# A change to a kernel

A Trainium2 kernel in raw Bass. Each change is traced through the code before it is run; then its result is given, and at the end why.

## The inputs

From the reference program:

~~~python
kernel_name = 'mk_flamingo_gated_d2_seqx_r4_02cdb5'
~~~

The reference program's inputs, by name, type and shape:

~~~text
x: float32 [16, 256, 256]
ctx_1024: float32 [16, 256, 256]
mask_B_ik0: int32 [16]
g_xattn: float32 [2]
g_ffn: float32 [2]
L0_xattn_Wq: float32 [256, 256]
L0_xattn_Wk: float32 [256, 256]
L0_xattn_Wv: float32 [256, 256]
L0_xattn_bv: float32 [256]
L0_xattn_Wo: float32 [256, 256]
L0_xattn_bo: float32 [256]
L0_ffn_gate_w: float32 [8, 256]
L0_ffn_up_w: float32 [8, 256, 256]
L0_ffn_up_b: float32 [8, 256]
L0_ffn_down_w: float32 [8, 256, 256]
L0_ffn_down_b: float32 [8, 256]
L0_ffn_sh_up_w: float32 [256, 256]
L0_ffn_sh_up_b: float32 [256]
L0_ffn_sh_down_w: float32 [256, 256]
L0_ffn_sh_down_b: float32 [256]
L1_xattn_W_q: float32 [256, 256]
L1_xattn_W_k: float32 [256, 256]
L1_xattn_W_v: float32 [256, 256]
L1_xattn_W_o: float32 [256, 256]
L1_ffn_Wp: float32 [256, 256]
L1_ffn_sim_matrix: float32 [8, 256]
L1_ffn_temperature: float32 []
L1_ffn_W1: float32 [8, 256, 1024]
L1_ffn_b1: float32 [8, 1024]
L1_ffn_W2: float32 [8, 1024, 256]
L1_ffn_b2: float32 [8, 256]
~~~

## The kernel

This version passes the check below. Parts that the changes do not touch are left out, as marked.

~~~python
from contextlib import ExitStack, nullcontext
import concourse.bass as bass
from concourse import mybir
P = 128
F32 = mybir.dt.float32
F32R = mybir.dt.float32r
BF16 = mybir.dt.bfloat16
I32 = mybir.dt.int32
U32 = mybir.dt.uint32
ALU = mybir.AluOpType
ACT = mybir.ActivationFunctionType
AX_X = mybir.AxisListType.X
# ... lines 13 to 15 left out
class Step:
    def __init__(self, pair, off, count):
        self.pair, self.off, self.count = pair, off, count
    def at(self, d):
        return self.pair * 2 + (self.off + d)
    def half(self, d):
        return self.pair + (self.off + d) // 2
    def par(self, d):
        return (self.off + d) % 2
    def has(self, d):
        return not isinstance(self.pair, int) or 0 <= self.at(d) < self.count
# ... lines 27 to 41 left out
def need(eng, sem, value, base=0):
    if isinstance(value, int) and value <= 0:
        return
    eng.wait_ge(sem, value + base)
# ... lines 46 to 50 left out
class Resident:
    def __init__(self, nc, ctx, tokens, width):
        def sb(name, shape, dt):
            return ctx.enter_context(nc.sbuf_tensor(name, shape, dt))
# ... lines 55 to 57 left out
        self.rows_sent = [[ctx.enter_context(nc.semaphore(f"rows_sent{layer}{n}")) for n in range(2)] for layer in range(2)]
# ... lines 59 to 61 left out
def clear_semaphores(nc, ctx_sems):
    with nc.Block() as block:
        @block.gpsimd
        def _(pool):
            for s in ctx_sems:
                pool.sem_clear(s)
def setup_phase(nc, keep, g_xattn, g_ffn):
    with ExitStack() as ctx:
# ... lines 70 to 74 left out
        def _(sp):
            for n, g in enumerate((g_xattn, g_ffn)):
                row = g.rearrange("(a n) -> a n", a=1)
                sp.dma_start(gates[:, 2 * n:2 * n + 2], row.to_broadcast((P, 2))).then_inc(gates_loaded, 16)
        @block.scalar
        def _(act):
# ... lines 81 to 83 left out
        def _(pool):
# ... lines 85 to 91 left out
TS = 256
# ... lines 93 to 102 left out
class Routed:
    def __init__(self, nc, ctx, layer, tokens, D, F):
        tag = f"t{layer}_"
        def sb(name, shape, dt=F32):
            return ctx.enter_context(nc.sbuf_tensor(tag + name, shape, dt))
# ... lines 108 to 115 left out
class ExpertWeights:
    def __init__(self, nc, ctx, layer, D, F):
        tag = f"t{layer}_"
        def sb(name, shape, dt=F32):
            return ctx.enter_context(nc.sbuf_tensor(tag + name, shape, dt))
        def sem(name):
            s = ctx.enter_context(nc.semaphore(tag + name))
            self.all_sems.append(s)
            return s
# ... lines 125 to 133 left out
    def load_first(self, eng, up_w, down_w, down_b):
# ... lines 135 to 137 left out
        eng.dma_start(self.down_bias[:], row.to_broadcast((P,) + tuple(down_b.shape))).then_inc(self.bias_loaded, 16)
def layer_phase(nc, keep, routed, layer, x_in, ctx_in, lens, weights, biases, F, up_b, gate, shared, load_experts, xs, x_acc):
    B, S, D = ctx_in.shape
    H, HD = 16, D // 16
    KC, TC = D // P, S // P
    causal = soft = layer == 0
    scale = HD ** -0.5
    PAIRS = ((0, 0), (1, 0), (2, 0), (0, 1), (1, 1), (0, 2))
    STACK = HD * len(PAIRS)
# ... lines 147 to 152 stand in the diff
    NP = 2 * GH
    PAD = VW - HD
    gate_col = layer
# ... lines 156 to 158 left out
    R = region_rows(tokens)
# ... lines 160 to 162 left out
    GW = E if soft else D + E
    J = tokens // TS
    all_sems = []
    with ExitStack() as ctx:
        def sb(name, shape, dt=F32):
            return ctx.enter_context(nc.sbuf_tensor(f"a{layer}_" + name, shape, dt))
        def pair(name, shape, dt=F32):
            return [sb(f"{name}{n}", shape, dt) for n in range(2)]
        def rsb(name, shape, dt=F32):
            return ctx.enter_context(nc.sbuf_tensor(f"r{layer}_" + name, shape, dt))
        def sem(name):
            s = ctx.enter_context(nc.semaphore(f"a{layer}_" + name))
            all_sems.append(s)
            return s
        def sems(name):
            return [sem(f"{name}{n}") for n in range(2)]
        def rsem(name):
            s = ctx.enter_context(nc.semaphore(f"r{layer}_" + name))
# ... lines 181 to 184 left out
        assert HH * HD == P
        ctx_rows = pair("ctx_rows", [P, TC, D])
        xn = pair("xn", [P, TC, D])
        xn_t = [pair(f"xn_t{n}_", [P, KC, S], F32R) for n in range(2)]
        ctx_t = [pair(f"ctx_t{n}_", [P, KC, S], F32R) for n in range(2)]
# ... lines 190 to 195 left out
        qk = sb("qk", [P, 2 * KC, S])
        rest = sb("rest", [P, 2 * KC, S])
        parts = pair("parts", [P, 2 * KC, 3, S], BF16)
        q_stack = pair("q_stack", [P, H, S], BF16)
        k_stack = pair("k_stack", [P, H, S], BF16)
# ... lines 201 to 209 stand in the diff
        den_recip = sb("den_recip", [P, KC, S])
        heads_t = pair("heads_t", [P, KC, S])
        if causal:
            mask_st = sb("mask_st", [P, 2, P], BF16)
            mask_ts = sb("mask_ts", [P, 2, P], BF16)
            bv_rows = sb("bv_rows", [P, KC, GH, 2, HD])
            bv_cols = sb("bv_cols", [P, KC, P])
            bo_rows = sb("bo_rows", [P, D])
        else:
            lens_i = sb("lens_i", [P, B], I32)
            lens_f = sb("lens_f", [P, B])
            iota_t = sb("iota_t", [P, S])
            neg_col = sb("neg_col", [P, 1])
            valid = sb("valid", [P, S])
            mask_row = pair("mask_row", [P, S], BF16)
# ... lines 225 to 297 left out
        stage = [ctx.enter_context(nc.psum_tensor(f"a{layer}_stage{n}", [P, 512], F32)) for n in range(2)]
# ... lines 299 to 310 left out
        bo_gated = sem("bo_gated")
# ... lines 312 to 332 left out
        k_done = sem("k_done")
        v_done = sem("v_done")
        q_ready = sem("q_ready")
        k_ready = sem("k_ready")
        v_ready = sem("v_ready")
        valid_done = sem("valid_done")
# ... lines 339 to 341 left out
        parts_ready = sem("parts_ready")
        stacked = [sems(f"stacked_half{n}_") for n in range(2)]
# ... lines 344 to 351 stand in the diff
        max_stacked = [sems(f"max_stacked_half{half}_") for half in range(2)]
        scores_t_done = sem("scores_t_done")
        probs_ready = sem("probs_ready")
        pv_done = sem("pv_done")
# ... lines 356 to 394 left out
        rows_sent = keep.rows_sent[layer]
        table_step = rsem("table_step")
        x_stored = rsem("x_stored")
        if soft:
# ... lines 399 to 407 left out
        N_CONSTS = 2 if causal else 1
        N_READY = 8
# ... lines 410 to 415 stand in the diff
        def stage_view(n):
            return stage[n % 2][:].rearrange("p (c h d) -> p c d h", c=KC * KC, d=HD) if n < 2 else stage[n % 2][:]
        def x_rows(b):
            at = b * TC
            return keep.x[:, at:at + TC, :] if isinstance(b, int) else keep.x[:, bass.ds(at, TC), :]
        block = ctx.enter_context(nc.Block())
        @block.sync
        def _(sp):
# ... lines 424 to 428 left out
            if causal:
                bv, bo = biases
                sp.dma_start(ctx_rows[1][:, 0], bv.rearrange("(a d) -> a d", a=1).to_broadcast((P, D))).then_inc(consts_loaded, 16)
                sp.dma_start(bo_rows[:], bo.rearrange("(a d) -> a d", a=1).to_broadcast((P, D))).then_inc(consts_loaded, 16)
            else:
                sp.dma_start(lens_i[:], lens.rearrange("(a n) -> a n", a=1).to_broadcast((P, B))).then_inc(consts_loaded, 16)
            sp.dma_start(up_b_rows[:], up_b.rearrange("e (c p) -> (e c) p", p=P)).then_inc(r_loaded, 16)
            if soft:
# ... lines 437 to 441 left out
                sp.dma_start(sh_down_bias[:], sh_down_b.rearrange("(a d) -> a d", a=1).to_broadcast((P, D))).then_inc(r_loaded, 16)
            else:
# ... lines 444 to 446 left out
                sp.dma_start(temp[:], temperature.rearrange("(a d) -> a d", a=1).to_broadcast((P, 1))).then_inc(r_loaded, 16)
            sp.wait_ge(consts_ready, N_READY)
            if causal:
                sp.wait_ge(bv_spread, 1)
            def store_x(i):
                b = i.at(-2) if soft else i.at(-1)
                sp.wait_ge(sh_added if soft else x_updated, b + 1)
                sp.dma_start(acc_tiles[b], x_rows(b)).then_inc(x_stored, 16)
            def step(i):
                if i.has(5):
                    need(sp, stats_done, i.at(3) + 1)
                    sp.dma_start(x_rows(i.at(5)), x_tiles[i.at(5)]).then_inc(x_loaded[i.par(5)], 16)
                if i.has(4):
                    need(sp, ctx_turned, i.at(2) + 1)
                    sp.dma_start(ctx_rows[i.par(4)][:], ctx_tiles[i.at(4)]).then_inc(ctx_loaded[i.par(4)], 16)
                if i.has(2):
                    p = i.par(2)
                    need(sp, parts_ready, i.at(2) + 1)
                    for half in range(2):
                        need(sp, scores_t_done, i.at(0) * H + HH * (half + 1))
                        hs = slice(half * HH, half * HH + HH)
                        at = 0
                        for q, k in PAIRS:
                            sp.dma_start(q_stack[p][at:at + HD, hs, :], parts[p][:, half, q, :]).then_inc(stacked[half][p], 16)
# ... lines 471 to 476 stand in the diff
                    store_x(i)
            pipeline(sp, step, B, FIRST, LAST, HEAD, TAIL)
# ... lines 479 to 486 left out
        def _(pool):
            for n in range(2):
                nc.gpsimd.memset(q_stack[n][STACK:P, :, :], 1.0).then_inc(ones_filled, 1)
# ... lines 490 to 492 left out
            if causal:
# ... lines 494 to 504 left out
            else:
                nc.gpsimd.iota(iota_t[:], pattern=[[1, S]], base=0, channel_multiplier=0,
                               allow_small_or_imprecise_dtypes=True).then_inc(consts_step, 1)
                nc.gpsimd.memset(neg_col[:], NEG_LO).then_inc(consts_step, 1)
                pool.wait_ge(consts_step, 3)
                nc.gpsimd.memset(neg_col[STACK:STACK + 1, :], NEG_HI).then_inc(consts_step, 1)
                pool.wait_ge(consts_step, 4)
            nc.gpsimd.memset(var_eps[:], 1.0).then_inc(consts_ready, 1)
            def rstd_of(b):
# ... lines 514 to 517 left out
                if causal:
                    pool.wait_ge(xn_ready, b + 1)
                    if isinstance(b, int) and b == 0:
                        pool.wait_ge(bo_gated, 1)
                    nc.gpsimd.tensor_tensor(x_rows(b), x_rows(b), bo_rows[:].unsqueeze(1).to_broadcast((P, TC, D)), ALU.add).then_inc(x_biased, 1)
# ... lines 523 to 537 left out
            nc.gpsimd.affine_select(out=before16[:], in_=before16[:], compare_op=ALU.is_gt, fill=0.0, base=0,
                                    pattern=[[1, P]], channel_multiplier=-1).then_inc(r_consts_step, 1)
            nc.gpsimd.iota(pad_rows[:, :, D + 1], pattern=[[P, TT]], base=tokens, channel_multiplier=1,
# ... lines 541 to 546 stand in the diff
                pool.wait_ge(sim_step, 2)
                nc.gpsimd.tensor_tensor(sim_rnorm[:], sim_ss_min[:], minus_half[0:E, 0:1], ALU.pow).then_inc(sim_step, 1)
            def route_rstd(i):
# ... lines 550 to 558 left out
            def bias_x(i):
                b = i.at(-1)
                pool.wait_ge(r_xn_ready, b + 1)
# ... lines 562 to 567 stand in the diff
                pool.wait_ge(rows_copied, b + 1)
                for k in range(2):
                    for c in range(TC):
                        pool.indirect_dma_start(out=xs, out_offset=bass.IndirectOffsetOnAxis(ap=slot[p][:, k, c:c + 1], axis=0),
                                                in_=rows[p][:, k, c, :], in_offset=None).then_inc(rows_sent[p], 16)
            def step(i):
                if i.has(2):
                    b, p = i.at(2), i.par(2)
                    pool.wait_ge(part_hi, b + 1)
                    nc.gpsimd.tensor_tensor(rest[:], qk[:], parts[p][:, :, 0, :], ALU.subtract).then_inc(part_rest, 1)
                if not soft and i.has(-2):
                    invert_norm(i)
                if i.has(2):
                    b, p = i.at(2), i.par(2)
                    pool.wait_ge(part_mid, b + 1)
                    nc.gpsimd.tensor_tensor(parts[p][:, :, 2, :], rest[:], parts[p][:, :, 1, :], ALU.subtract).then_inc(parts_ready, 1)
                if i.has(-1):
                    route_rstd(i)
                    if soft:
# ... lines 587 to 592 stand in the diff
            for n in range(2):
                pool.wait_ge(rows_sent[n], 16 * 2 * TC * B // 2)
        @block.vector
        def _(dve):
            for n in range(2):
                nc.vector.memset(v_pad[n][:], 0.0).then_inc(consts_ready, 1)
                nc.vector.memset(k_stack[n][STACK:P, :, :], 1.0).then_inc(consts_ready, 1)
            for at, value in ((0, 0.0), (PAD, 1.0), (PAD + HD, 0.0)):
                nc.vector.memset(ones_pad[:, at:at + HD], value).then_inc(consts_ready, 1)
            dve.wait_ge(consts_ready, N_READY)
            dve.wait_ge(consts_loaded, 16 * N_CONSTS)
            if causal:
                for m in range(KC):
                    src = ctx_rows[1][:, 0, m * P:(m + 1) * P].rearrange("p (half n d) -> p half n d", half=2, d=HD)
                    for half in range(2):
                        last = nc.vector.tensor_copy(bv_rows[:, m, :, half, :], src[:, half])
                last.then_inc(bv_spread, 1)
            else:
                nc.vector.tensor_copy(lens_f[:], lens_i[:]).then_inc(bo_gated, 1)
                dve.wait_ge(bo_gated, 1)
# ... lines 613 to 629 left out
            for c in range(KC):
                for m in range(KC):
                    src = w_rows[:, 3, c, m * P:(m + 1) * P].rearrange("p (half n d) -> p half n d", half=2, d=HD)
# ... lines 633 to 635 left out
            for n in range(3):
                dve.wait_ge(w_hi_done, n + 1)
                nc.vector.tensor_tensor(w_view(w_t[1], n), stage_view(n), w_view(w_t[0], n).bitcast(F32), ALU.subtract).then_inc(w_ready, 1)
# ... lines 639 to 642 left out
            if causal:
# ... lines 644 to 646 left out
                nc.vector.tensor_scalar(bo_rows[:], bo_rows[:], keep.tanh_gates[:, gate_col:gate_col + 1], None, ALU.mult).then_inc(bo_gated, 1)
            dve.wait_ge(r_consts_ready, 1)
            dve.wait_ge(r_loaded, 16 * N_LOADS)
            if soft:
                nc.vector.tensor_scalar(sh_down[:], sh_down[:], 0.5, None, ALU.mult)
                nc.vector.tensor_scalar(sh_down_bias[:], sh_down_bias[:], keep.tanh_gates[:, ffn_gate_col:ffn_gate_col + 1], None,
                                        ALU.mult).then_inc(prep_done, 1)
            else:
                dve.wait_ge(sim_step, 3)
                nc.vector.tensor_scalar(sim_unit[:], sim_rows[:], sim_rnorm[:, 0:1], None, ALU.mult).then_inc(sim_step, 1)
                nc.vector.reciprocal(temp_recip[:], temp[:]).then_inc(prep_done, 1)
                dve.wait_ge(prep_done, 1)
# ... lines 659 to 675 stand in the diff
                dve.wait_ge(pv_done, b * GROUPS + (m + 1) * 2)
                nc.vector.reciprocal(den_recip[:, m, cols], pv[m][:, S + part * P:S + part * P + P]).then_inc(recip_done, 1)
            def divide(i, d, m):
                b, p = i.at(d), i.par(d)
                need(dve, o_done, b - 1)
                dve.wait_ge(recip_done, (b * KC + m + 1) * TC)
                nc.vector.tensor_tensor(heads_t[p][:, m, :], pv[m][:, 0:S], den_recip[:, m, :], ALU.mult).then_inc(heads_t_ready, 1)
            def update_x(i):
                b = i.at(-1)
                dve.wait_ge(o_done, b + 1)
                if causal:
                    dve.wait_ge(x_biased, b + 1)
# ... lines 688 to 700 stand in the diff
                nc.vector.tensor_tensor(lo, bank[:], hi.bitcast(F32), ALU.subtract).then_inc(ready, 1)
            def row_maxima(i, h):
                dve.wait_ge(scores_done, i.at(1) * H + h + 1)
                bank = scores[h % 2]
                if causal:
                    nc.vector.reduce_max(row_max[:, 0, h:h + 1], bank[:, 0:P], AX_X)
                    nc.vector.reduce_max(row_max[:, 1, h:h + 1], bank[:, P:3 * P], AX_X).then_inc(maxed, 1)
                else:
                    nc.vector.reduce_max(row_max[:, :, h], bank[:].rearrange("p (c t) -> p c t", c=TC), AX_X).then_inc(maxed, 1)
            def split_max(i, half):
                b = i.at(1)
                n = 2 * b + half + 1
                hs = slice(half * HH, half * HH + HH)
                dve.wait_ge(maxed, b * H + HH * (half + 1))
# ... lines 715 to 727 stand in the diff
                for c in range(TC):
                    last = nc.vector.bn_stats(r_stats[:, c, :], keep.x[:, b * TC + c, :])
                last.then_inc(r_stats_done, 1)
# ... lines 731 to 735 left out
            def route_apply(i):
                b, p = i.at(-1), i.par(-1)
                dve.wait_ge(r_rstd_done, b + 1)
                need(dve, rows_sent[p], i.half(-1) * 16 * 2 * TC)
                for c in range(TC):
                    last = nc.vector.tensor_scalar(rows[p][:, 0, c, 0:D], keep.x[:, b * TC + c, :], r_mean_var[:, c, 0:1],
                                                   r_rstd[:, c:c + 1], ALU.subtract, ALU.mult)
# ... lines 743 to 752 left out
            def pick_top(i):
                wait_apart(dve, gate_copied if soft else scores_ready, i.at(-2) + 1, consts_ready, 1)
# ... lines 755 to 757 left out
            def pick_index(i):
# ... lines 759 to 763 left out
                nc.vector.tensor_tensor(below_top[:], top[:], top[:, :, 0:1].to_broadcast((P, TC, E)), ALU.subtract).then_inc(below_done, 1)
# ... lines 765 to 776 left out
            def sum_shares(i):
# ... lines 778 to 780 left out
                if soft:
# ... lines 782 to 785 left out
                    nc.vector.tensor_tensor(share[:], exps[:, :, 0:2], exp_recip[:].unsqueeze(2).to_broadcast((P, TC, 2)), ALU.mult).then_inc(share_step, 1)
                else:
                    nc.vector.tensor_tensor(share_sum[:], exps[:, :, 0], exps[:, :, 1], ALU.add).then_inc(share_step, 1)
            def weigh_rows(i):
# ... lines 790 to 802 left out
                nc.vector.tensor_copy(rows[p][:, :, :, D + 1], token_ids[:, bass.ds(b * TC, TC)].unsqueeze(1).to_broadcast((P, 2, TC))).then_inc(rows_ready, 1)
            def place_rows(i):
# ... lines 805 to 807 left out
                nc.vector.tensor_tensor(place[:], stage[1][:, 0:TC * E].rearrange("p (c e) -> p c e", c=TC),
                                        next_row[:].unsqueeze(1).to_broadcast((P, TC, E)), ALU.add).then_inc(placed, 1)
                dve.wait_ge(placed, b + 1)
                nc.vector.tensor_tensor(next_row[:], next_row[:], stage[1][:, TC * E:TC * E + E], ALU.add).then_inc(counted, 1)
                nc.vector.tensor_tensor(place_of[:].rearrange("p k c e -> p k (c e)"), one_hot[:].rearrange("p k c e -> p k (c e)"),
                                        place[:].rearrange("p c e -> p (c e)").unsqueeze(1).to_broadcast((P, 2, TC * E)), ALU.mult).then_inc(place_picked, 1)
# ... lines 814 to 819 left out
            def bend_hidden(i):
# ... lines 821 to 823 left out
                nc.vector.scalar_tensor_tensor(out=flat[0], in0=flat[1], scalar=1.0, in1=flat[0],
                                               op0=ALU.add, op1=ALU.mult).then_inc(sh_hidden_ready, 1)
            def add_shared(i):
# ... lines 827 to 830 left out
                nc.vector.scalar_tensor_tensor(out=at, in0=stage[1][:], scalar=keep.tanh_gates[:, ffn_gate_col:ffn_gate_col + 1],
                                               in1=at, op0=ALU.mult, op1=ALU.add).then_inc(sh_added, 1)
            def step(i):
# ... lines 834 to 837 left out
                if not causal and i.has(2):
                    evac_k(i)
                for h in range(H):
                    if h == 12 and i.has(4):
# ... lines 842 to 872 stand in the diff
                    if h == 10 and i.has(-1):
# ... lines 874 to 882 stand in the diff
                    if h == 12 and soft and i.has(-2):
                        bend_hidden(i)
# ... lines 885 to 888 left out
                    if h == 14 and i.has(4):
                        ln_apply(i.at(4), i.par(4))
# ... lines 891 to 900 stand in the diff
                steps[0] += 1
                ins.then_inc(table_step, 1)
                dve.wait_ge(table_step, steps[0])
            dve.wait_ge(counted, B)
            tail_step(nc.vector.tensor_tensor(pad_slot_f[:], next_row[:].unsqueeze(2).to_broadcast((P, E, TT)),
                                              pad_offset[:].unsqueeze(1).to_broadcast((P, E, TT)), ALU.add))
            nc.vector.tensor_copy(pad_slot[:], pad_slot_f[:])
            tail_step(nc.vector.tensor_tensor(count[:], next_row[:], region_start[:], ALU.subtract))
            tail_step(nc.vector.tensor_tensor(beyond[:], count[:].unsqueeze(2).to_broadcast((P, E, J)),
                                              full_steps[:].unsqueeze(1).to_broadcast((P, E, J)), ALU.is_gt))
# ... lines 911 to 915 left out
            tail_step(nc.vector.tensor_tensor(past[:], tile_iota[:].unsqueeze(2).to_broadcast((P, tiles, E)),
                                              ends[:].unsqueeze(1).to_broadcast((P, tiles, E)), ALU.is_ge))
            tail_step(nc.vector.reduce_sum(region[:], past[:], AX_X))
            tail_step(nc.vector.tensor_tensor(past_tiles[:], past[:], n_tiles[:].unsqueeze(1).to_broadcast((P, tiles, E)), ALU.mult))
            tail_step(nc.vector.reduce_sum(first_tile[:], past_tiles[:], AX_X))
            tail_step(nc.vector.tensor_tensor(in_region[:], tile_iota[:], first_tile[:], ALU.subtract))
            tail_step(nc.vector.tensor_scalar(row_f[:], region[:], float(R), None, ALU.mult))
            tail_step(nc.vector.scalar_tensor_tensor(out=row_f[:], in0=in_region[:], scalar=float(TS), in1=row_f[:], op0=ALU.mult, op1=ALU.add))
# ... lines 924 to 933 left out
        def _(act):
            for n in range(3):
                act.wait_ge(w_turned, n + 1)
                nc.scalar.activation(w_view(w_t[0], n), stage_view(n), ACT.Copy).then_inc(w_hi_done, 1)
            act.wait_ge(w_turned, 4)
            nc.scalar.activation(wo_t[:].rearrange("p m d -> p (m d)"), stage[1][:], ACT.Copy).then_inc(wo_ready, 1)
# ... lines 940 to 942 left out
            if causal:
                act.wait_ge(bv_turned, 1)
                nc.scalar.activation(bv_cols[:].rearrange("p m c -> p (m c)"), stage[0][:, 0:KC * P], ACT.Copy).then_inc(bv_copied, 1)
            act.wait_ge(prep_turned, 1)
            nc.scalar.activation(routed.up_bias[:], stage[0][:, 0:E * FC], ACT.Copy).then_inc(prep_copied, 1)
            act.wait_ge(prep_turned, 2)
            if soft:
                nc.scalar.activation(gate_w[:], stage[1][:, 0:KC * E].rearrange("p (k e) -> p k e", k=KC), ACT.Copy).then_inc(prep_copied, 1)
                act.wait_ge(prep_turned, 3)
                nc.scalar.activation(sh_up_bias[:], stage[0][:, 0:KC], ACT.Copy)
                nc.scalar.activation(sh_half_bias[:], stage[0][:, 0:KC], ACT.Copy, scale=0.5).then_inc(prep_copied, 1)
                act.wait_ge(prep_copied, 3)
            else:
                nc.scalar.activation(gate_w[:, :, 0:D], stage[1][:].rearrange("p (k d) -> p k d", k=KC), ACT.Copy).then_inc(prep_copied, 1)
                act.wait_ge(prep_turned, 3)
                nc.scalar.activation(sim_t[:], stage[0][:, 0:KC * E].rearrange("p (k e) -> p k e", k=KC), ACT.Copy).then_inc(prep_copied, 1)
                act.wait_ge(prep_turned, 4)
                nc.scalar.activation(gate_w[:, :, D:D + E], stage[1][:, 0:KC * E].rearrange("p (k e) -> p k e", k=KC), ACT.Copy).then_inc(prep_copied, 1)
            def evac_q(i):
# ... lines 962 to 964 left out
                nc.scalar.activation(qk[:, 0:KC, :].rearrange("p c s -> p (c s)"), stage[0][:], ACT.Copy, scale=scale).then_inc(q_ready, 1)
            def evac_k(i):
                b = i.at(2)
                act.wait_ge(k_done, b + 1)
                nc.scalar.activation(qk[:, KC:2 * KC, :].rearrange("p c s -> p (c s)"), stage[0][:], ACT.Copy).then_inc(k_ready, 1)
            def evac_v(i):
                b, p = i.at(1), i.par(1)
                act.wait_ge(v_done, b + 1)
                need(act, pv_done, (b - 1) * GROUPS)
                nc.scalar.activation(v_pad[p][:, PAD:].rearrange("p (n w) -> p n w", w=VW)[:, :, 0:HD],
                                     stage[1][:].rearrange("p (n w) -> p n w", w=HD), ACT.Copy).then_inc(v_ready, 1)
            def cut_hi(i):
                b, p = i.at(2), i.par(2)
                act.wait_ge(q_ready, b + 1)
                act.wait_ge(k_ready, b + 1)
                for half in range(2):
                    need(act, stacked[half][p], i.half(2) * 16 * STACK_DMAS)
                nc.scalar.activation(parts[p][:, :, 0, :], qk[:], ACT.Copy).then_inc(part_hi, 1)
            def cut_mid(i):
                act.wait_ge(part_rest, i.at(2) + 1)
                nc.scalar.activation(parts[i.par(2)][:, :, 1, :], rest[:], ACT.Copy).then_inc(part_mid, 1)
# ... lines 986 to 998 stand in the diff
                need(act, q_done, b - 1)
                nc.scalar.activation(xn_t[p][0][:].rearrange("p c s -> p (c s)"), stage[0][:], ACT.Copy).then_inc(xn_hi_done, 1)
            def evac_ctx(i):
                b, p = i.at(3), i.par(3)
                act.wait_ge(ctx_turned, b + 1)
                need(act, v_done, b - 1)
                nc.scalar.activation(ctx_t[p][0][:].rearrange("p c s -> p (c s)"), stage[1][:], ACT.Copy).then_inc(ctx_hi_done, 1)
            def exponentials(i, h):
                b = i.at(0)
                width = 3 * P if causal else 4 * P
                act.wait_ge(scores_t_done, b * H + h + 1)
                if h % GH == 0:
                    need(act, pv_done, b * GROUPS + h // GH - 1)
                nc.scalar.activation(probs[h % NP][:, 0:width], scores_t[h % 2][:, 0:width], ACT.Exp).then_inc(probs_ready, 1)
            def evac_gate(i):
                b = i.at(-2)
                act.wait_ge(gate_done, b + 1)
                if soft:
                    need(act, index_done, b)
                    nc.scalar.activation(raw_scores[:], stage[1][:, 0:TC * E].rearrange("p (c e) -> p c e", c=TC), ACT.Copy).then_inc(gate_copied, 1)
                else:
# ... lines 1020 to 1023 left out
                    for c in range(TC):
                        last = nc.scalar.activation(raw_scores[:, c, :], stage[c][:, D:D + E], ACT.Copy)
# ... lines 1026 to 1039 left out
            def evac_route(i):
                b = i.at(-1)
                act.wait_ge(r_xn_turned, b + 1)
# ... lines 1043 to 1051 stand in the diff
                    evac_q(i)
                if i.has(0):
                    stack_max(i, 0, 1)
                if causal and i.has(2):
                    evac_k(i)
# ... lines 1057 to 1081 stand in the diff
            pipeline(act, step, B, FIRST, LAST, HEAD, TAIL)
        @block.tensor
        def _(pe):
# ... lines 1085 to 1102 left out
            if causal:
# ... lines 1104 to 1110 left out
            if soft:
# ... lines 1112 to 1120 left out
                pe.wait_ge(bo_gated, 1)
# ... lines 1122 to 1140 left out
            def turn(bank, src, done):
                for kc in range(KC):
                    for c in range(TC):
                        last = nc.tensor.transpose(bank[:, kc * S + c * P:kc * S + c * P + P], src(c, kc), keep.ident[:])
# ... lines 1145 to 1153 left out
            def project(bank, n, cols, done):
                for c in range(TC):
                    for kc in range(KC):
                        for w, x in TERMS:
                            last = nc.tensor.matmul(bank[:, c * D:(c + 1) * D], cols[x][:, kc, c * P:(c + 1) * P], w_t[w][:, n, kc, :],
                                                    start=(kc == 0 and (w, x) == TERMS[0]), stop=(kc == KC - 1 and (w, x) == TERMS[-1]))
# ... lines 1160 to 1166 stand in the diff
            def project_q(i):
                b, p = i.at(2), i.par(2)
                pe.wait_ge(xn_t_ready, b + 1)
                need(pe, max_t_ready, 2 * i.at(0) + 1)
                need(pe, r_xn_t_ready, i.upto(-2))
                project_t(stage[0], 0, xn_t[p], q_done)
            def turn_max_late(i):
                need(pe, ctx_t_ready, i.upto(2))
                if soft:
# ... lines 1176 to 1178 left out
                need(pe, v_ready, i.upto(0))
                need(pe, x_updated, i.at(-1))
                turn_max(i, 0, 1)
            def project_k(i):
                b, p = i.at(2), i.par(2)
                pe.wait_ge(ctx_t_ready, b + 1)
                pe.wait_ge(q_ready, b + 1)
                project_t(stage[0], 1, ctx_t[p], k_done)
# ... lines 1187 to 1266 left out
            def score_head(i, h):
                b, p = i.at(1), i.par(1)
                if h % HH == 0:
                    pe.wait_ge(stacked[h // HH][p], (i.half(1) + 1) * 16 * STACK_DMAS)
                need(pe, maxed, b * H + h - 1)
                bank, q, k = scores[h % 2], q_stack[p], k_stack[p]
                at = slice(0, STACK + MASK_ROWS)
                if causal:
# ... lines 1275 to 1280 left out
                    for c in range(TC):
                        last = nc.tensor.matmul(bank[:, c * S:(c + 1) * S], q[at, h, c * P:(c + 1) * P], k[at, h, :], start=True, stop=True)
                last.then_inc(scores_done, 1)
# ... lines 1284 to 1293 stand in the diff
                    nc.tensor.matmul(bank[:, P:2 * P], k[at, h, 0:P], q[at, h, P:S], start=True, stop=True)
                    nc.tensor.matmul(bank[:, 2 * P:3 * P], keep.ident16[:], mask_ts[:, 1, :], start=True, stop=False)
# ... lines 1296 to 1300 left out
            def mix_group(i, d, g):
                b, p = i.at(d), i.par(d)
                pe.wait_ge(probs_ready, b * H + (g + 1) * GH)
                if g == 0:
                    pe.wait_ge(v_ready, b + 1)
# ... lines 1306 to 1308 left out
                own = PAD * (1 - half)
                for what in range(2):
                    for t in range(TC):
                        first, col = (t * P, t * S) if causal else (0, t * S)
                        for n in range(GH):
                            h = g * GH + n
                            at = own + (t * H + h) * VW
                            cols = v_pad[p][:, at:at + VW] if what == 0 else ones_pad[:, own:own + VW]
                            last = nc.tensor.matmul(bank[n * VW:(n + 1) * VW, what * S + first:what * S + S], cols,
                                                    probs[h % NP][:, col:col + S - first], start=(half == 0 and what == 0 and t == 0),
                                                    stop=(half == 1 and what == 1 and t == TC - 1), tile_position=(0, n * VW))
                last.then_inc(pv_done, 1)
            def step(i):
                if i.has(2):
                    project_q(i)
                if i.has(-1):
                    mix_group(i, -1, GROUPS - 1)
# ... lines 1326 to 1329 left out
                for h in range(H):
                    if i.has(1):
                        score_head(i, h)
                    if i.has(0):
# ... lines 1334 to 1352 stand in the diff
                    if h == 13 and i.has(-1):
                        turn_route(i)
                    if h == 15 and soft and i.has(-2):
# ... lines 1356 to 1358 left out
def expert_phase(nc, keep, routed, held, layer, F, act_func, up_w, down_w, down_b, xs, x_acc):
# ... lines 1360 to 1362 left out
    KC, FC = D // P, F // P
    tiles = tile_count(tokens)
    tag = f"e{layer}_"
# ... lines 1366 to 1369 left out
    with ExitStack() as ctx:
        def sb(name, shape, dt=F32):
            return ctx.enter_context(nc.sbuf_tensor(tag + name, shape, dt))
        def sem(name):
            s = ctx.enter_context(nc.semaphore(tag + name))
            all_sems.append(s)
            return s
# ... lines 1377 to 1390 left out
        def bank(name):
            return ctx.enter_context(nc.psum_tensor(tag + name, [P, 512], F32))
        turned = bank("turned")
# ... lines 1394 to 1434 left out
        def cut_weights_lo(eng, ops, e, n):
            eng.wait_ge(w_hi_done, e + 1)
            ops.tensor_tensor(up_lo[n][:], up[n][:], up_hi[n][:].bitcast(F32), ALU.subtract).then_inc(w_cut[n], 1)
            ops.tensor_tensor(down_lo[n][:], down[n][:], down_hi[n][:].bitcast(F32), ALU.subtract).then_inc(w_cut[n], 1)
# ... lines 1439 to 1443 left out
        def _(sp):
            def load_rows(t, n):
# ... lines 1446 to 1451 left out
                sp.dma_start(xs_rows[n][:], xs[bass.ds(row, TS), :].rearrange("(c p) w -> p c w", p=P)).then_inc(xs_loaded[n], 16)
# ... lines 1453 to 1470 left out
        def _(pool):
# ... lines 1472 to 1496 left out
        def _(dve):
            def turn_out(t, n):
                dve.wait_ge(xs_turned, t + 1)
                src = turned[:, 0:KC * TS]
                if split:
                    hi, lo = (parts[n][:].rearrange("p k s -> p (k s)") for parts in (xs_hi, xs_lo))
                    nc.vector.tensor_copy(hi, src).then_inc(xs_hi_done, 1)
                    dve.wait_ge(xs_hi_done, t + 1)
                    nc.vector.tensor_tensor(lo, src, hi.bitcast(F32), ALU.subtract).then_inc(xs_t_ready, 1)
                else:
                    nc.vector.tensor_copy(xs_t[n][:].rearrange("p k s -> p (k s)"), src).then_inc(xs_t_ready, 1)
            def cut_hidden(t):
                for g in range(N_BANKS):
                    hi, lo = (x[:, g * PER_BANK:(g + 1) * PER_BANK, :].rearrange("p k s -> p (k s)") for x in (hidden_hi, hidden_lo))
                    dve.wait_ge(hidden_hi_done, N_BANKS * t + g + 1)
                    nc.vector.tensor_tensor(lo, h_bank[g][:], hi.bitcast(F32), ALU.subtract).then_inc(hidden_cut, 1)
# ... lines 1513 to 1519 left out
            def step(i):
# ... lines 1521 to 1531 left out
                nc.vector.tensor_tensor(y_biased[p][:], y_bank[:].rearrange("p (c d) -> p c d", c=TT),
                                        down_bias[:, bass.ds(e, 1), :].to_broadcast((P, TT, D)), ALU.add).then_inc(bias_added, 1)
# ... lines 1534 to 1543 left out
        def _(act):
            def round_hidden(t, g):
# ... lines 1546 to 1548 left out
                nc.scalar.activation(hidden_hi[:, g * PER_BANK:(g + 1) * PER_BANK, :].rearrange("p k s -> p (k s)"),
                                     h_bank[g][:], ACT.Copy).then_inc(hidden_hi_done, 1)
            def step(i):
                t = i.at(0)
                e = expert_of(act, t)
                for fc in range(FC):
# ... lines 1555 to 1558 left out
                    nc.scalar.activation(out, h_bank[g][:, at:at + TS], act_func,
                                         bias=routed.up_bias[:, bass.ds(e * FC + fc, 1)]).then_inc(hidden_ready, 1)
# ... lines 1561 to 1565 left out
        def _(pe):
# ... lines 1567 to 1614 left out
def gated_flamingo(nc, p, out):
    x, ctx_in, lens = p["x"], p["ctx_1024"], p["mask_B_ik0"]
    B, S, D = x.shape
# ... lines 1618 to 1647 left out
def kernel(**inputs):
# ... lines 1649 to 1658 left out
    B, S, D = inputs["x"].shape
# ... lines 1660 to 1663 left out
~~~

## The check

Each version is built for the chip and then run in the instruction-level simulator with its race detector on. The run must end, and the outputs must be finite and agree with the reference within bounds. A version can fail by a data race, a semaphore race, a deadlock, NaN or inf, wrong values, a read of memory that it has not written, or a refusal by the build. The simulator fills memory that was never written with NaN and refuses most reads of bytes that still belong to an earlier tile. The race detector takes semaphore waits and drains, with what follows from them, as order. Queue order serves between TensorE's matmuls and transposes, except in the row-tile case below; on another engine it does not order a compute instruction's write after an earlier compute instruction's read, whatever the distance. It also counts as data races, when nothing orders them, two engines on one PSUM bank and 32-partition quadrant, reads included; two matmuls from different row tiles of one tiling mode into one bank and quadrant; and two Pool instructions in which different Q7 cores both read or both write the same 16 partitions, the cores being counted from each operand's start partition. A wait on an engine's compute instruction covers its earlier compute instructions. Most reads of SBUF or PSUM bytes last written under another tensor's name are refused, padding included.

## Change 1, to the kernel above

~~~diff
--- before.py
+++ after.py
@@ -147,6 +147,7 @@
     MASK_ROWS = 0 if causal else 2
     MAX_ROW = STACK + MASK_ROWS
     HH = H // 2
+    MP = 2
     VW = 2 * HD
     GH = P // VW
     GROUPS = H // GH
@@ -201,9 +202,8 @@
         v_pad = pair("v_pad", [P, PAD + TC * H * VW])
         ones_pad = sb("ones_pad", [P, PAD + HD + PAD])
         row_max = sb("row_max", [P, TC, H])
-        max_rest = sb("max_rest", [P, TC, H])
-        max_parts = sb("max_parts", [P, TC, 2, 3, HH], BF16)
-        max_t = [pair(f"max_t{half}_", [3 * HH, S], BF16) for half in range(2)]
+        max_parts = sb("max_parts", [P, TC, 2, MP, HH], BF16)
+        max_t = [pair(f"max_t{half}_", [MP * HH, S], BF16) for half in range(2)]
         probs = [sb(f"probs{n}", [P, 512]) for n in range(NP - 4)] + [w_rows[:, n].rearrange("p c d -> p (c d)") for n in range(4)]
         wo_rows = probs[0][:].rearrange("p (o m n half d) -> p o m n half d", o=KC, m=KC, n=GH, half=2)
         wo_t = sb("wo_t", [P, KC, D])
@@ -344,8 +344,6 @@
         scores_done = sem("scores_done")
         maxed = sem("maxed")
         max_hi = sem("max_hi")
-        max_r1 = sem("max_r1")
-        max_mid = sem("max_mid")
         max_ready = sem("max_ready")
         max_turned = sem("max_turned")
         max_t_ready = sem("max_t_ready")
@@ -410,6 +408,7 @@
         N_LOADS = 6 if soft else 4
         SHARES = 5 if soft else 2
         STACK_DMAS = 2 * len(PAIRS) + (0 if causal else 1)
+        GATE_AT, O_AT, V_AT, RANK_AT, CTX_AT = (1, 4, 6, 9, 12) if soft else (2, 5, 8, 10, 13)
         FIRST, LAST, HEAD, TAIL = -3, B + 1, B + 5, 0
         def w_view(w, n):
             return w[:, n].rearrange("p c (o d h) -> p (c o) d h", o=KC, d=HD) if n < 2 else w[:, n].rearrange("p c d -> p (c d)")
@@ -471,6 +470,7 @@
                             sp.dma_start(k_stack[p][at:at + HD, hs, :], parts[p][:, KC + half, k, :]).then_inc(stacked[half][p], 16)
                             at += HD
                         if not causal:
+                            need(sp, valid_done, 2 * i.at(2) + 2)
                             row = mask_row[p][STACK:STACK + 2, :].unsqueeze(1).to_broadcast((2, HH, S))
                             sp.dma_start(k_stack[p][STACK:STACK + 2, hs, :], row).then_inc(stacked[half][p], 16)
                 if i.has(-2 if soft else -1):
@@ -541,6 +541,8 @@
                            allow_small_or_imprecise_dtypes=True).then_inc(r_consts_step, 1)
             pool.wait_ge(r_consts_step, 6)
             nc.gpsimd.memset(r_rstd[:], 1.0).then_inc(r_consts_ready, 1)
+            if not causal:
+                pool.wait_ge(bo_gated, 1)
             if not soft:
                 pool.wait_ge(sim_step, 1)
                 nc.gpsimd.tensor_scalar(sim_ss_min[:], sim_ss[:], 1e-24, None, ALU.max).then_inc(sim_step, 1)
@@ -562,6 +564,15 @@
                 if isinstance(b, int) and b == 0:
                     pool.wait_ge(prep_done, 1)
                 nc.gpsimd.tensor_tensor(x_rows(b), x_rows(b), sh_down_bias[:].unsqueeze(1).to_broadcast((P, TC, D)), ALU.add).then_inc(sh_x_biased, 1)
+            def mark_valid(i):
+                b, p = i.at(3), i.par(3)
+                n = slice(b, b + 1)
+                need(pool, k_ready, b)
+                nc.gpsimd.tensor_scalar(valid[:], iota_t[:], lens_f[:, n], None, ALU.is_lt).then_inc(valid_done, 1)
+                need(pool, stacked[1][p], i.half(3) * 16 * STACK_DMAS)
+                need(pool, valid_done, 2 * b + 1)
+                nc.gpsimd.tensor_scalar(mask_row[p][STACK:STACK + 2, :], iota_t[STACK:STACK + 2, :], lens_f[STACK:STACK + 2, n],
+                                        neg_col[STACK:STACK + 2, :], ALU.is_ge, ALU.mult).then_inc(valid_done, 1)
             def send_rows(i):
                 b, p = i.at(-2), i.par(-2)
                 wait_apart(pool, rows_ready, b + 1, consts_ready, 1)
@@ -587,6 +598,8 @@
                         bias_x(i)
                 if i.has(4):
                     rstd_of(i.at(4))
+                if not causal and i.has(3):
+                    mark_valid(i)
                 if i.has(-2):
                     send_rows(i)
             pipeline(pool, step, B, FIRST, LAST, HEAD, TAIL)
@@ -659,17 +672,10 @@
             def evac_k(i):
                 b, p = i.at(2), i.par(2)
                 need(dve, part_rest, b)
-                if not causal:
-                    n = bass.ds(b, 1)
-                    nc.vector.tensor_scalar(valid[:], iota_t[:], lens_f[:, n], None, ALU.is_lt).then_inc(valid_done, 1)
-                    if i.has(0):
-                        dve.wait_ge(stacked[1][p], i.half(2) * 16 * STACK_DMAS)
-                    nc.vector.tensor_scalar(mask_row[p][STACK:STACK + 2, :], iota_t[STACK:STACK + 2, :], lens_f[STACK:STACK + 2, n],
-                                            neg_col[STACK:STACK + 2, :], ALU.is_ge, ALU.mult).then_inc(valid_done, 1)
-                    dve.wait_ge(valid_done, 2 * b + 2)
-                    dve.wait_ge(k_done, b + 1)
-                    nc.vector.tensor_tensor(qk[:, KC:2 * KC, :], stage[0][:].rearrange("p (c s) -> p c s", c=KC),
-                                            valid[:].unsqueeze(1).to_broadcast((P, KC, S)), ALU.mult).then_inc(k_ready, 1)
+                dve.wait_ge(valid_done, 2 * b + 2)
+                dve.wait_ge(k_done, b + 1)
+                nc.vector.tensor_tensor(qk[:, KC:2 * KC, :], stage[0][:].rearrange("p (c s) -> p c s", c=KC),
+                                        valid[:].unsqueeze(1).to_broadcast((P, KC, S)), ALU.mult).then_inc(k_ready, 1)
             def invert_dens(i, d, m, part):
                 b = i.at(d)
                 cols = slice(part * P, part * P + P)
@@ -688,13 +694,6 @@
                 at = x_rows(b).rearrange("p c d -> p (c d)")
                 nc.vector.scalar_tensor_tensor(out=at, in0=stage[1][:], scalar=keep.tanh_gates[:, gate_col:gate_col + 1],
                                                in1=at, op0=ALU.mult, op1=ALU.add).then_inc(x_updated, 1)
-            def evac_v(i):
-                b, p = i.at(1), i.par(1)
-                dve.wait_ge(v_done, b + 1)
-                need(dve, pv_done, (b - 1) * GROUPS)
-                out = v_pad[p][:, PAD:].rearrange("p (n w) -> p n w", w=VW)[:, :, 0:HD]
-                src = stage[1][:].rearrange("p (n w) -> p n w", w=HD)
-                nc.vector.tensor_copy(out, src).then_inc(v_ready, 1)
             def turned_lo(i, out, bank, hi_done, ready):
                 hi, lo = (x[:].rearrange("p c s -> p (c s)") for x in out[i.par(3)])
                 dve.wait_ge(hi_done, i.at(3) + 1)
@@ -715,13 +714,8 @@
                 need(dve, max_turned, n - 2)
                 nc.vector.tensor_scalar(max_parts[:, :, half, 0, :], row_max[:, :, hs], -1.0, None, ALU.mult).then_inc(max_hi, 1)
                 dve.wait_ge(max_hi, n)
-                nc.vector.scalar_tensor_tensor(out=max_rest[:, :, hs], in0=row_max[:, :, hs], scalar=-1.0, in1=max_parts[:, :, half, 0, :],
-                                               op0=ALU.mult, op1=ALU.subtract).then_inc(max_r1, 1)
-                dve.wait_ge(max_r1, n)
-                nc.vector.tensor_copy(max_parts[:, :, half, 1, :], max_rest[:, :, hs]).then_inc(max_mid, 1)
-                dve.wait_ge(max_mid, n)
-                nc.vector.tensor_tensor(max_parts[:, :, half, 2, :], max_rest[:, :, hs], max_parts[:, :, half, 1, :],
-                                        ALU.subtract).then_inc(max_ready, 1)
+                nc.vector.scalar_tensor_tensor(out=max_parts[:, :, half, 1, :], in0=row_max[:, :, hs], scalar=-1.0,
+                                               in1=max_parts[:, :, half, 0, :], op0=ALU.mult, op1=ALU.subtract).then_inc(max_ready, 1)
             def route_stats(i):
                 b = i.at(-1)
                 wait_apart(dve, x_updated, b + 1, consts_ready, 1)
@@ -842,31 +836,29 @@
                         dve.wait_ge(stats_done, i.at(4) + 1)
                     if i.has(1):
                         row_maxima(i, h)
-                    if h == 2 and not soft and i.has(-2):
+                    if h == GATE_AT + 1 and not soft and i.has(-2):
                         floor_ss(i)
-                    if h == 3 and i.has(-2):
+                    if h == GATE_AT + 2 and i.has(-2):
                         if not soft:
                             scale_scores(i)
                         pick_top(i)
-                    if h == 4 and i.has(-2):
+                    if h == GATE_AT + 3 and i.has(-2):
                         pick_index(i)
-                    if h == 5 and i.has(-2):
+                    if h == GATE_AT + 4 and i.has(-2):
                         index_to_float(i)
-                    if h == 5 and i.has(-1):
+                    if h == O_AT + 1 and i.has(-1):
                         update_x(i)
-                    if h == 6 and i.has(-2):
+                    if h == GATE_AT + 4 and i.has(-2):
                         mark_chosen(i)
-                    if h == 6 and i.has(-1):
+                    if h == O_AT + 2 and i.has(-1):
                         route_stats(i)
-                    if h == 7 and not causal and i.has(1):
-                        evac_v(i)
-                    if h == 7 and i.has(-1):
+                    if h == O_AT + 3 and i.has(-1):
                         route_mean(i)
                     if h == 8 and i.has(1):
                         split_max(i, 0)
                     if h == 9 and i.has(3):
                         turned_lo(i, xn_t, stage[0], xn_hi_done, xn_t_ready)
-                    if h == 10 and i.has(-2):
+                    if h == RANK_AT + 1 and i.has(-2):
                         place_rows(i)
                     if h == 10 and i.has(-2):
                         sum_shares(i)
@@ -874,9 +866,9 @@
                         route_apply(i)
                     if h == 11 and i.has(4):
                         ln_stats(i.at(4), i.half(4), i.par(4))
-                    if h == 11 and i.has(-2):
+                    if h == RANK_AT + 2 and i.has(-2):
                         sum_slots(i)
-                    if h == 13 and i.has(3):
+                    if h == CTX_AT + 1 and i.has(3):
                         turned_lo(i, ctx_t, stage[1], ctx_hi_done, ctx_t_ready)
                     if h == 12 and i.has(4):
                         ln_mean(i.at(4))
@@ -891,10 +883,10 @@
                     if h == 15 and i.has(0):
                         invert_dens(i, 0, 0, 1)
                         divide(i, 0, 0)
+                if i.has(1):
+                    split_max(i, 1)
                 if soft and i.has(-2):
                     add_shared(i)
-                if i.has(1):
-                    split_max(i, 1)
             pipeline(dve, step, B, FIRST, LAST, HEAD, TAIL)
             steps = [0]
             def tail_step(ins):
@@ -986,13 +978,11 @@
             def stack_max(i, d, half):
                 b, p = i.at(d), i.par(d)
                 act.wait_ge(max_turned, 2 * b + half + 1)
-                need(act, max_stacked[half][p], i.half(d) * 48)
+                need(act, max_stacked[half][p], i.half(d) * 16)
                 turned = max_t[half][p]
-                nc.scalar.activation(turned[:], stage[half][0:3 * HH, 0:S // 2].bitcast(BF16), ACT.Copy).then_inc(max_t_ready, 1)
+                nc.scalar.activation(turned[:], stage[half][0:MP * HH, 0:S // 2].bitcast(BF16), ACT.Copy).then_inc(max_t_ready, 1)
                 act.wait_ge(max_t_ready, 2 * b + half + 1)
-                for j in range(3):
-                    act.dma_start(q_stack[p][MAX_ROW + j:MAX_ROW + j + 1, half * HH:half * HH + HH, :],
-                                  turned[j * HH:(j + 1) * HH, :]).then_inc(max_stacked[half][p], 16)
+                act.dma_start(q_stack[p][MAX_ROW:MAX_ROW + MP, half * HH:half * HH + HH, :], turned[:]).then_inc(max_stacked[half][p], 16)
             def evac_xn(i):
                 b, p = i.at(3), i.par(3)
                 act.wait_ge(xn_turned, b + 1)
@@ -1043,9 +1033,9 @@
                 need(act, sh_up_done if soft else gate_done, b)
                 nc.scalar.activation(r_xn_t[:].rearrange("p k s -> p (k s)"), stage[0][:], ACT.Copy).then_inc(r_xn_t_ready, 1)
             def copy_rows(i):
-                b, p = i.at(-1), i.par(-1)
+                b, p = i.at(-2), i.par(-2)
                 act.wait_ge(r_xn_ready, b + 1)
-                need(act, rows_sent[p], i.half(-1) * 16 * 2 * TC)
+                need(act, rows_sent[p], i.half(-2) * 16 * 2 * TC)
                 nc.scalar.activation(rows[p][:, 1, :, 0:D], rows[p][:, 0, :, 0:D], ACT.Copy).then_inc(rows_copied, 1)
             def step(i):
                 if i.has(2):
@@ -1057,25 +1047,25 @@
                 for h in range(H):
                     if i.has(0):
                         exponentials(i, h)
-                    if h == 7 and causal and i.has(1):
+                    if h == V_AT + 1 and i.has(1):
                         evac_v(i)
                     if h == 1 and i.has(2):
                         cut_hi(i)
-                    if h == 1 and i.has(-2):
+                    if h == GATE_AT and i.has(-2):
                         evac_gate(i)
                     if h == 3 and soft and i.has(-2):
                         bend_up(i)
                     if h == 5 and i.has(2):
                         cut_mid(i)
-                    if h == 6 and i.has(-2):
+                    if h == GATE_AT + 5 and i.has(-2):
                         route_exps(i)
                     if h == 8 and i.has(3):
                         evac_xn(i)
-                    if h == 12 and i.has(3):
+                    if h == CTX_AT and i.has(3):
                         evac_ctx(i)
                     if h == 13 and i.has(1):
                         stack_max(i, 1, 0)
-                    if h == 13 and i.has(-1):
+                    if h == 10 and i.has(-2):
                         copy_rows(i)
                     if h == 14 and i.has(-1):
                         evac_route(i)
@@ -1160,7 +1150,7 @@
                 last.then_inc(done, 1)
             def turn_max(i, d, half):
                 wait_apart(pe, max_ready, 2 * i.at(d) + half + 1, consts_ready, N_READY)
-                turned = stage[half][0:3 * HH, 0:S // 2].bitcast(BF16)
+                turned = stage[half][0:MP * HH, 0:S // 2].bitcast(BF16)
                 for c in range(TC):
                     last = nc.tensor.transpose(turned[:, c * P:(c + 1) * P], max_parts[:, c, half].rearrange("p j h -> p (j h)"), keep.ident16[:])
                 last.then_inc(max_turned, 1)
@@ -1284,10 +1274,10 @@
             def score_head_t(i, h):
                 b, p = i.at(0), i.par(0)
                 if h % HH == 0:
-                    pe.wait_ge(max_stacked[h // HH][p], (i.half(0) + 1) * 48)
+                    pe.wait_ge(max_stacked[h // HH][p], (i.half(0) + 1) * 16)
                 need(pe, probs_ready, b * H + h - 1)
                 bank, q, k = scores_t[h % 2], q_stack[p], k_stack[p]
-                at = slice(0, MAX_ROW + 3)
+                at = slice(0, MAX_ROW + MP)
                 if causal:
                     nc.tensor.matmul(bank[:, 0:P], keep.ident16[:], mask_ts[:, 0, :], start=True, stop=False)
                     nc.tensor.matmul(bank[:, 0:P], k[at, h, 0:P], q[at, h, 0:P], start=False, stop=True)
@@ -1334,19 +1324,19 @@
                         score_head_t(i, h)
                         if h % GH == 1 and h > GH:
                             mix_group(i, 0, h // GH - 1)
-                    if h == 1 and i.has(-2):
+                    if h == GATE_AT and i.has(-2):
                         gate_rows_of(i)
                     if h == 2 and soft and i.has(-2):
                         shared_up(i)
-                    if h == 4 and i.has(-1):
+                    if h == O_AT and i.has(-1):
                         project_heads(i)
-                    if h == 6 and i.has(1):
+                    if h == V_AT and i.has(1):
                         project_v(i)
                     if h == 8 and i.has(3):
                         turn_xn(i)
-                    if h == 9 and i.has(-2):
+                    if h == RANK_AT and i.has(-2):
                         rank(i)
-                    if h == 12 and i.has(3):
+                    if h == CTX_AT and i.has(3):
                         turn_ctx(i)
                     if h == 12 and i.has(1):
                         turn_max_early(i)
~~~

### Trace

1. The hunks in order.
 - `MP = 2` is added. `max_rest` goes, and `max_parts` and `max_t` shrink from three parts to `MP`.
 - Semaphores `max_r1` and `max_mid` go.
 - `GATE_AT, O_AT, V_AT, RANK_AT, CTX_AT` are defined per layer.
 - SP waits on `valid_done` before the mask DMA.
 - Pool waits on `bo_gated` when not causal.
 - Pool gains `mark_valid` at `at(3)`, called before `send_rows`.
 - DVE `evac_k` loses the mask work, and DVE `evac_v` goes.
 - `split_max` shrinks to two instructions.
 - DVE slots move, and `split_max(i, 1)` goes before `add_shared`.
 - ACT `stack_max` uses one DMA, with counts of 16 instead of 48.
 - `copy_rows` moves to `at(-2)` at h 10. ACT now does `evac_v` in both layers.
 - PE `turn_max` and `score_head_t` use `MP`, and PE slots move.

2. Sizes. `STACK` is HD*6. `stage_view` and `evac_q` fit KC*S = 512, with KC = TC = 2, so D = S = 256, HD = 16, STACK = 96, HH = 8, VW = 32, GH = 4, GROUPS = 4. `MAX_ROW` is 96 (causal) or 98. SBUF use falls.

3. Trips. FIRST = -3, LAST = B+1 and HEAD = B+5 with TAIL = 0 fit a fully unrolled run of B+5 trips, though the body of `pipeline` is left out. On that reading `n = slice(b, b + 1)` has integer ends, so `lens_f[:, n]` is one column. Were `b` symbolic, this would be less certain than the former `bass.ds(b, 1)`.

4. Does the single max DMA have legal shapes and the right order? Source `turned[:]` is [16, 256], rows (j h). Destination `q_stack[p][MAX_ROW:MAX_ROW + MP, 8 heads, :]` is [2, 8, 256], walked j, h, s. Both hold 4096 elements in the same order. The SP line already copies `parts[p][:, half, q, :]`, [128, 256], into [16, 8, 256], so unequal ranks with equal counts are accepted in this kernel. The destination takes partitions from dim 0 only, which meets the Trainium skill's page on DMA.

5. Counts: one DMA gives 16 per use of `max_stacked[half][p]`. For b = 0, PE waits (0+1)*16; for b = 2, ACT needs 1*16 before rewriting `turned`, and PE waits 32. Consistent.

6. Values. The transpose input is [128, 2*8], its output 16 partitions by 128, read as `stage[half][0:16, 0:128].bitcast(BF16)`, [16, 256]. The matmul covers rows 0 to `MAX_ROW + MP`. `k_stack` rows past the mask hold 1.0 from `memset(k_stack[n][STACK:P...])`, and both q rows are rewritten. With two bf16 parts the subtracted maximum is slightly off, but the same offset enters every exponential of one query, so numerator and denominator share it. No value fault.

7. Removed waits in `split_max`. `max_r1` used to order the last `row_max` read on DVE. Now the last reader is the instruction that increments `max_ready`. Who orders the next trip's `reduce_max` writes after it? For half 0, PE `turn_max_early` at h 12 takes `max_ready` 2b+1, and next trip's `row_maxima` waits `scores_done` from later PE instructions. For half 1, `turn_max_late` takes 2b+2; its call is unprinted, presumably in the four lines before PE's head loop, and `row_maxima` at h 8 waits on a later PE matmul. The read of part 0 waits `max_hi` n, and reuse of `max_parts` waits `max_turned` n-2. These close it.

8. `mark_valid` operands. `iota_t` and `neg_col` are written by Pool itself, with waits up to `consts_step` 4. `lens_f` is written by DVE with `bo_gated`, which Pool now awaits. Does that wait deadlock? DVE's copy needs `consts_ready` 8: seven from DVE, one from Pool's `var_eps` memset, which comes earlier in Pool's code; and SP's loads. DVE waits for `sim_step` 3 only later. It clears. All operands are SBUF with fp32 pointer scalars, fine for GpSimd.

9. Q7 cores. The second instruction starts at partition 96, so core 0 reads `iota_t` where core 6 did in the first. `need(pool, valid_done, 2 * b + 1)` stands between; for b = 0 that is 1, so it is emitted. Afterwards, next trip's Pool subtract waits `part_hi` b+1, which ACT gives after `k_ready` b+1, which DVE gives after `valid_done` 2b+2. That chain separates the following full-width instruction too; the intervening `send_rows` only issues DMAs.

10. `valid` reuse: Pool needs `k_ready` b, meaning `evac_k` of b-1 has read it. `evac_k` waits 2b+2, and increments for b+1 cannot begin before `k_ready` b+1, so `valid_done` counts cannot blur.

11. `mask_row[p]` is read by both half DMAs of b-2, but Pool waits only `stacked[1][p]`. Is the half 0 read ordered? `mark_valid` runs a trip earlier than the old code. In that trip b-2 is `at(1)`. With has(0), `part_hi` comes from ACT's `cut_hi` at h 1, after `exponentials(i, 0)`, which waits `scores_t_done`; PE ran `score_head` h 0 before it, with `pe.wait_ge(stacked[0][p], ...)`. For b = 2, `at(0)` is -1, so this chain is absent; `rstd_of(i.at(4))` comes first, and its waits are left out, but it needs the statistics DVE makes by h 12, after `row_maxima` took `scores_done`. B is even by `B // 2`, so if b = 2 exists then `at(4)` = 3 exists. It closes, on one unseen wait.

12. SP: `valid_done` 2*at(2)+2 was produced in the trip before. No cycle, since Pool's waits there need only that trip's DVE and ACT progress.

13. `copy_rows`: source `rows[p]` was filled in the previous trip, and `r_xn_ready` b+1 orders it. In the same trip `route_apply` writes the other parity. Two trips' reuse waits `rows_sent`, whose sends wait `rows_copied`. It copies columns 0:D; `weigh_rows` prints a write at D+1 only, the rest being left out.

14. `evac_v` on ACT: same buffers and `v_ready`, with `v_done` b+1 and `pv_done` (b-1)*GROUPS. The output is fp32 in SBUF. PE's stage users that wait on `v_ready` see the same count.

15. Slot order, layer 1: gate PE/ACT h 2, DVE 3 to 6, heads 5 and `update_x` 6, V 8 and ACT 9, rank 10 and place 11, `sum_slots` 12, ctx 13 and DVE 14. PE at h needs DVE only to h-2, and each consumer sits at or after its producer. `route_exps` at ACT 7 precedes `sum_shares` at DVE 10. Stage 1 keeps the order gate, heads, V, rank, ctx. Layer 0 keeps its old numbers but for `mark_chosen` at 5, after `index_to_float` in code; its inner wait is unseen, and h 6's `scores_done` reached only h 4 work, so it could not have relied on that.

16. Weighing. No fault is found on printed lines. The riskiest access is Pool's `mask_row` write one trip early; the line that closes it is `pe.wait_ge(stacked[h // HH][p], ...)` reached through `scores_t_done` or `rstd_of`. The forecast is that the version passes, with doubt left over the unprinted stage and rstd waits.

Verdict before the run: it passes the check (chance of passing: 77 in 100).

### Result

The version failed with a data race.

~~~text
RaceCondition: Serialization hazard (Pool instruction with Q7 core 0 reading SBUF partitions 96-111 then Pool instruction with Q7 core 6 reading SBUF partitions 96-111): the earlier instruction is Pool instruction #384 and engine Pool is only synchronized with Pool instructions through #383 when the current instruction issues; two Q7 cores both reading, or both writing, the same 16 SBUF partitions at the same time can corrupt data and hang the Pool engine (seen on trn2 hardware). Make the Pool engine wait for the earlier instruction's completion before it issues the current one.
Earlier instruction:
I-13152 :  PL TensorScalarPtr wait:S[a1_valid_done]>=11 out=[dt.bfloat16@a1_mask_row1_set+24576:[[256, 2], [1, 256]]] in=[dt.float32@a1_iota_t_set+24576:[[256, 2], [1, 256]], dt.float32@a1_lens_f_set+1541:[[16, 2], [1, 1]], dt.float32@a1_neg_col_set+96:[[1, 2], [1, 1]]] op0=AluOpType.is_ge reverse0=False op1=AluOpType.mult reverse1=False apply_transpose=False is_tensor_scalar_addr=False is_scalar_tensor_tensor=False is_tensor_tensor_scan=False negate_second_output=False  update:S[a1_valid_done]++1
Current instruction:
I-13158 :  PL DMACopy out=[dt.float32@routed_rows_dram_set:[[258, 35584], [1, 258]]] in=[dt.float32@r1_rows0_set:[[1032, 128], [1, 258]], dt.uint32@r1_slot0_set:[[4, 128], [1, 1]], R[Pool_last_index_13156]] queue=qPoolDynamic mode=Copy oob_is_err=True cce_op=AluOpType.bypass single_packet=False ant_dge_precooked=False  update:S[rows_sent10]+=16
~~~

## Trying a fix

The earlier instruction, I-13152 (Pool #384), is the `mask_row` write of `mark_valid`. Its `wait:S[a1_valid_done]>=11` gives 2b+1 with b = 5, and that covers only #383, the `valid` write. Its operands start at partition 96, so core 0 reads 96-111. The same trip then calls `send_rows` for batch 0, whose `pool.indirect_dma_start` reads `slot[0]` from partition 0, so core 6 reads 96-111. Nothing between waits for #384: `rows_ready` and `rows_copied` follow other work. The change set this off by placing `mark_valid(i)`, moved from DVE to Pool, before `send_rows(i)`; step 9 dismissed those DMAs. Pool must wait for `valid_done` 2b+2. Placed at the end of `mark_valid`, that wait covers whatever Pool instruction comes next. No other printed Pool call has this slip.

~~~diff
--- before.py
+++ after.py
@@ -574,4 +574,5 @@
                 nc.gpsimd.tensor_scalar(mask_row[p][STACK:STACK + 2, :], iota_t[STACK:STACK + 2, :], lens_f[STACK:STACK + 2, n],
                                         neg_col[STACK:STACK + 2, :], ALU.is_ge, ALU.mult).then_inc(valid_done, 1)
+                pool.wait_ge(valid_done, 2 * b + 2)
             def send_rows(i):
                 b, p = i.at(-2), i.par(-2)
~~~

Pool itself has made exactly 2b+2 increments of `valid_done` at the new wait, so it cannot deadlock, and later increments follow it. Message instruction #384 is then complete before any indirect DMA issues. In the other direction, the wait for 2b+1 already stands between an earlier trip's DMA and the write at partition 96. The main doubt is a fault hidden later: layer 1's moved routing slots and `copy_rows` had barely run when the check stopped. Chance of passing: 84 in 100.

The patched version failed with a data race.

~~~text
RaceCondition: Serialization hazard (Pool instruction with Q7 core 6 reading SBUF partitions 96-111 then Pool instruction with Q7 core 0 reading SBUF partitions 96-111): the earlier instruction completes at semaphore $103 >= 320 and engine Pool has only waited for $103 >= 256 when the current instruction issues; two Q7 cores both reading, or both writing, the same 16 SBUF partitions at the same time can corrupt data and hang the Pool engine (seen on trn2 hardware). Make the Pool engine wait for the earlier instruction's completion before it issues the current one.
Earlier instruction:
[cut]
~~~

### A second try, on top of the first

The first fault is gone; the opposite order, which it hid, now shows. The message is cut, so its instructions are inferred. Core 6 then core 0 fits the indirect DMAs of `send_rows`, then the `mask_row` instruction at partition 96. Each batch adds 16 * 2 * TC = 64 to its parity's `rows_sent`: 320 is a fifth batch, 256 a fourth. `mark_valid` for batch b follows the sends of b-6 in the previous trip. Pool learns of them likely only through `rstd_of(i.at(4))`, behind DVE's `route_apply`, which waits for that batch. When b is the last batch, `i.has(4)` is false; B = 16 gives b = 15 and batch 9, the fifth odd one. The wait for `valid_done` does not cover DMA completion. Moving `mark_valid` to Pool exposed this; it must wait for the sends of `at(-3)` itself.

~~~diff
--- before.py
+++ after.py
@@ -572,4 +572,5 @@
                 need(pool, stacked[1][p], i.half(3) * 16 * STACK_DMAS)
                 need(pool, valid_done, 2 * b + 1)
+                need(pool, rows_sent[i.par(-3)], (i.half(-3) + 1) * 16 * 2 * TC)
                 nc.gpsimd.tensor_scalar(mask_row[p][STACK:STACK + 2, :], iota_t[STACK:STACK + 2, :], lens_f[STACK:STACK + 2, n],
                                         neg_col[STACK:STACK + 2, :], ALU.is_ge, ALU.mult).then_inc(valid_done, 1)
~~~

For batch 15 the new wait asks 64 * 5 = 320, the number in the message. Before any send its value is at most zero and `need` emits nothing. The sends it counts were issued by Pool a trip earlier, so no deadlock follows, and the next increments of that parity come after it. Sends of `at(-4)` were covered a trip earlier. The doubt left is the drain trips and whatever the left-out lines hold. Chance of passing: 88 in 100.

The patched version passed the check.

The passing run confirms both waits. It does not test the path guessed through `rstd_of`, whose waits are left out, and the patched version was not run on a chip. B = 16 follows from `lens_f` stepping by 16. The first try's "No other printed Pool call has this slip" and its "the wait for 2b+1 already stands between" are false for the sends before `mark_valid`. The patch cures both orders.

## Why change 1 failed

The deciding rule is the check's: two Pool instructions that nothing orders must not both read, or both write, the same 16 partitions through different Q7 cores, the cores being counted from each operand's start. The messages show that an indirect DMA issued by Pool counts among them.

The second fault adds a rule. Such a DMA completes at its own semaphore, here `rows_sent`. A wait on a later Pool compute instruction covers earlier compute work, not those sends.

Before the change DVE wrote `mask_row`, so no Pool instruction in the batch loop's printed lines started at partition 96. The full-width neighbours and the sends kept every core on its own partitions.

On a chip harm is possible: the message says that two cores on the same partitions can corrupt data and hang the Pool engine, as seen on trn2, but nothing printed shows this for a pair with a DMA.

The trace in hindsight. Step 9 went wrong. It saw that the second instruction's cores are shifted and separated it from the full-width `tensor_scalar` before it and the subtract after it, then dismissed the direct neighbour: "the intervening `send_rows` only issues DMAs". That an indirect DMA issued by Pool stands outside the rule was assumed, not checked. The Trainium skill's page on DMA has Q7 cores generating such descriptors. Tracing `rows_ready` and `rows_copied` back would have shown no printed path from `valid_done` 12. The step also never asked about the sends of the previous trip, which come before `mark_valid`; the last batch, where `i.has(4)` is false, is the trip to test.

Step 15 also errs: in layer 0 `copy_rows` moved as well, from `at(-1)` at h 13 to `at(-2)` at h 10. Step 11's concern over `mask_row` was not reported, and the patched version keeps those waits. Step 12's "Pool's waits there need only that trip's DVE and ACT progress" leaves out `stacked[1][p]`, which counts SP's DMAs; those are issued a trip earlier, so its conclusion that there is no cycle stands. Step 3's integer b agrees with the message's `lens_f` offset, 96 * 16 + 5 = 1541.

To carry over. When work moves to Pool on operands that start at a partition other than 0, check every neighbouring Pool instruction, before and after it and in the first and last trips too, for a wait on its completion wherever different Q7 cores would both read, or both write, the same 16 partitions. For an indirect DMA a wait on a later Pool compute instruction does not serve; a wait on the DMA's own semaphore does, made by Pool or by work that Pool then waits for.
